# A change to a kernel

A Trainium2 kernel in raw Bass. Each change is traced through the code before it is run; then its result is given, and at the end why.

## The inputs

From the reference program:

~~~python
kernel_name = 'mk_conv_seq_d4_conv_nchw1024_r4_b827c9'
~~~

The reference program's inputs, by name, type and shape:

~~~text
x: float32 [1, 256, 32, 32]
L0_conv_mask: float32 [1, 4, 8, 8]
L0_conv_w1: float32 [64, 64, 1, 1]
L0_conv_w2: float32 [64, 16, 3, 3]
L0_conv_w3: float32 [256, 16, 1, 1]
L1_conv_w1: float32 [64, 256, 1, 1]
L1_conv_gn1_scale: float32 [64]
L1_conv_gn1_bias: float32 [64]
L1_conv_w_off: float32 [27, 64, 3, 3]
L1_conv_b_off: float32 [27]
L1_conv_w2: float32 [64, 64, 3, 3]
L1_conv_gn2_scale: float32 [64]
L1_conv_gn2_bias: float32 [64]
L1_conv_w3: float32 [256, 64, 1, 1]
L1_conv_gn3_scale: float32 [256]
L1_conv_gn3_bias: float32 [256]
L2_conv_w1: float32 [64, 256, 1, 1]
L2_conv_b1: float32 [64]
L2_conv_w_off: float32 [18, 64, 3, 3]
L2_conv_b_off: float32 [18]
L2_conv_w2: float32 [64, 64, 3, 3]
L2_conv_b2: float32 [64]
L2_conv_w3: float32 [256, 64, 1, 1]
L2_conv_b3: float32 [256]
L3_conv_theta_w: float32 [16, 256]
L3_conv_theta_b: float32 [16]
L3_conv_phi_w: float32 [16, 256]
L3_conv_phi_b: float32 [16]
L3_conv_g_w: float32 [16, 256]
L3_conv_g_b: float32 [16]
L3_conv_w_w: float32 [256, 16]
L3_conv_w_b: float32 [256]
L3_conv_bn_gamma: float32 [256]
L3_conv_bn_beta: float32 [256]
~~~

## The kernel

This version passes the check below. Parts that the changes do not touch are left out, as marked.

~~~python
from contextlib import ExitStack
import concourse.bass as bass
from concourse import mybir
F32 = mybir.dt.float32
F32R = mybir.dt.float32r
I32 = mybir.dt.int32
ALU = mybir.AluOpType
ACT = mybir.ActivationFunctionType
P = 128
C = 256
CT = C // P
H = W = 32
N = H * W
HALF = N // 2
TILES = N // P
ROWS = P // W
HID = 64
TAPS = 9
TAPSETS = 6
PAIRS = TAPS // 2
CORNERS = 4
PATCH = CORNERS * HID
PW = W + 2
GROUPS0 = 4
G0 = HID // GROUPS0
D = 16
EPS = 1e-5
MAGIC = 1.5 * 2.0 ** 23
SLOT = 32
RUN = N // P
RING = 5
TPAD = H
FIRST = [("w1c", CT * G0), ("w1m", CT * GROUPS0), ("mask", 64), ("w2c", TAPSETS * G0),
         ("w2m", GROUPS0), ("w3c", HID), ("w3m", GROUPS0), ("ident", P)]
SECOND = [("g2", P), ("g8", P), ("base", 3 * TILES * TAPS),
          ("b1w1", CT * HID), ("b1off", TAPS * 27), ("b1boff", 27), ("b1w2", 5 * HID), ("b1w3", C),
          ("gn1s", 1), ("gn1b", 1), ("gn2s", 1), ("gn2b", 1), ("gn3s", CT), ("gn3b", CT),
          ("b2w1", CT * HID), ("b2off", TAPS * 18), ("b2boff", 18), ("b2w2", 5 * HID), ("b2w3", C),
          ("b2b1", 1), ("b2b2", 1), ("b2b3", CT),
          ("pgw", CT * 2 * D), ("pgb", 2 * D), ("thw", CT * D), ("thb", 1), ("www", C),
          ("bns", CT), ("bnb", CT)]
B_C1 = 0
B_OM = 2
B_W4 = 3
B_OFF = 4
B_ST = 4
B_ST1 = 6
B_C3 = 4
def width(fields):
    return sum(n for _, n in fields)
def conv_chain(nc, x_in, first_in, second_in, wb_in, out):
    with ExitStack() as ctx:
        def sb(name, shape, dt=F32):
            return ctx.enter_context(nc.sbuf_tensor(name, shape, dt))
        def sem(name):
            return ctx.enter_context(nc.semaphore(name))
        x0 = sb("x0", [P, CT, N])
        x1 = sb("x1", [P, CT, N])
        x2 = sb("x2", [P, CT, N])
        x3 = sb("x3", [P, CT, N])
        yo = sb("yo", [P, CT, N])
        first = sb("first", [P, width(FIRST)])
        second = sb("second", [P, width(SECOND)])
        fld = {}
# ... lines 65 to 69 left out
        ident = fld["ident"]
# ... lines 71 to 76 left out
        feat = sb("feat", [HID, N + RUN])
        split = sb("split", [P, PW, PW], F32R)
        offw = [sb(f"offw{b}", [P, TAPS, 4, SLOT], F32R) for b in range(2)]
        om_sb = sb("om_sb", [2 * SLOT, N])
        m0 = sb("m0", [P, N])
        hid = [sb(f"hid{b}", [HID, N]) for b in range(3)]
        feat_t = sb("feat_t", [P, RUN + 1, HID])
        bias_pos = [sb(f"bias_pos{b}", [P, 3, TILES, TAPS]) for b in range(2)]
        pos = sb("pos", [P, 3, TILES * TAPS])
# ... lines 86 to 90 left out
        sig = sb("sig", [P, TILES * TAPS])
        hat_m = sb("hat_m", [P, 2, TILES * TAPS])
        idx = [sb(f"idx{b}", [P, TILES * TAPS], I32) for b in range(2)]
        G = sb("G", [P, RING, TAPS, PATCH])
        GW = sb("GW", [P, 2, CORNERS, TAPS, HID])
        sT = sb("sT", [P, PAIRS + 1, N])
        st = sb("st", [P, CT, 2, 6])
        mv = sb("mv", [P, CT, 2])
        gm = sb("gm", [P, CT, 2])
# ... lines 100 to 103 left out
        zeros = sb("zeros", [TPAD, P])
# ... lines 105 to 109 left out
        ps = ctx.enter_context(nc.psum_tensor("ps", [P, 8, 512], F32))
        table = [nc.dram_tensor(f"table{b}", (TPAD + N, PATCH), F32, kind="Internal").ap()
# ... lines 112 to 125 left out
        s_omA, s_omD = sem("s_omA"), sem("s_omD")
# ... lines 127 to 143 left out
        s_hat, s_sig, s_w4 = sem("s_hat"), sem("s_sig"), sem("s_w4")
        s_gather = [[sem(f"s_gather{b}_{t}") for t in range(TILES)] for b in range(2)]
        s_gw = sem("s_gw")
        s_st = sem("s_st")
        s_sT = sem("s_sT")
        s_pgm, s_pg = sem("s_pgm"), sem("s_pg")
        s_thm, s_th = sem("s_thm"), sem("s_th")
        s_mtm, s_mt, s_atm, s_at = sem("s_mtm"), sem("s_mt"), sem("s_atm"), sem("s_at")
        s_wy, s_fin, s_yo, s_out = sem("s_wy"), sem("s_fin"), sem("s_yo"), sem("s_out")
        block = ctx.enter_context(nc.Block())
        def half(ap, h):
            return ap[:, h * HALF:(h + 1) * HALF]
        def interior(h, upper):
            p0, r0 = (HID, 0) if upper else (0, 1)
            r0 += h * H // 2
            return pad[p0:p0 + HID, r0:r0 + H // 2, 1:1 + W]
        def half_rows(h):
            return slice(1 + h * H // 2, 1 + (h + 1) * H // 2)
        def as_rows(ap):
            return ap.rearrange("p (y x) -> p y x", x=W)
        def quarter(m, h):
            return ps[:, B_C3 + 2 * m + h, :]
        QUARTERS = [(h, m) for h in range(2) for m in range(CT)]
        def table_view(tab, row, side):
            return tab[row:row + N, side * P:(side + 1) * P].rearrange("(p j) e -> p j e", j=RUN)
        def table_source():
            ap = feat_t[:, 0:RUN, :]
            return bass.AP(ap.tensor, ap.offset, [list(ap.ap[0]), [HID, RUN], [1, 2 * HID]])
        @block.sync
        def _(sp):
            sp.dma_start(first[:], first_in).then_inc(s_first, 16)
            sp.dma_start(x0[:, 1, :], x_in[1]).then_inc(s_x[1], 16)
            sp.dma_start(second[:], second_in).then_inc(s_second, 16)
            sp.dma_start(at_w[D:D + 1, :], wb_in).then_inc(s_wb, 16)
            sp.wait_ge(s_zero, 1)
            for b in range(2):
                sp.dma_start(table[b][0:TPAD, 0:P], zeros[:]).then_inc(s_tab[b], 16)
                sp.dma_start(table[b][N:N + TPAD, P:PATCH], zeros[:]).then_inc(s_tab[b], 16)
            for b in range(2):
                sp.wait_ge(s_ftA, b + 1)
                sp.wait_ge(s_ftD, b + 1)
                sp.dma_start(table_view(table[b], TPAD, 0), table_source()).then_inc(s_tab[b], 16)
            for q, (h, m) in enumerate(QUARTERS):
                if q % 2 == 0:
                    sp.wait_ge(s_yo, q + 1)
                    sp.dma_start(half(out[m], h), half(yo[:, m, :], h)).then_inc(s_out, 16)
            sp.wait_ge(s_out, 16 * len(QUARTERS))
        @block.gpsimd
        def _(pool):
# ... lines 193 to 205 left out
            pool.tensor_copy(mask[:].rearrange("p (y r x) -> p y r x", r=4, x=W),
                             mask_x[:, :, None, :].to_broadcast([P, 8, 4, W])).then_inc(s_mask, 1)
            def power(norm, p, m):
                pool.wait_ge(s_var, norm)
                pool.tensor_tensor(rstd[0:p, 0:m], var[0:p, 0:m], half_neg[0:p, 0:m],
                                   ALU.pow).then_inc(s_pow, 1)
            def gathers(b):
                pool.wait_ge(s_idx, b + 1)
                pool.wait_ge(s_tab[b], 64)
                for t in range(TILES):
                    done = b * TILES + t
                    if done >= RING:
                        pool.wait_ge(s_gw, done - RING + 1)
                    for k in range(TAPS):
                        n = t * TAPS + k
                        pool.indirect_dma_start(
                            out=G[:, done % RING, k, :], out_offset=None, in_=table[b],
                            in_offset=bass.IndirectOffsetOnAxis(ap=idx[b][:, n:n + 1], axis=0),
                        ).then_inc(s_gather[b][t], 16)
            power(1, HID, 1)
            gathers(0)
# ... lines 227 to 231 left out
        def _(dve):
            steps = [0]
            def then(ins):
                steps[0] += 1
                ins.then_inc(s_d, 1)
                dve.wait_ge(s_d, steps[0])
            def channel_stats(norm, p, m):
                for i in range(m):
                    then(dve.bn_aggr(mv[0:p, i, :], st[0:p, i, :, :].rearrange("p a b -> p (a b)")))
                for i in range(m):
                    ins = dve.scalar_tensor_tensor(out=mv[0:p, i, 1:2], in0=mv[0:p, i, 0:1],
                                                   scalar=mv[0:p, i, 0:1], in1=mv[0:p, i, 1:2],
                                                   op0=ALU.mult, op1=ALU.add)
                    ins.then_inc(s_mv, 1) if i == m - 1 else then(ins)
            def scale_bias(norm, p, m, stats, gamma, beta):
                dve.wait_ge(s_pow, norm)
                then(dve.tensor_tensor(sc[0:p, 0:m], rstd[0:p, 0:m], gamma, ALU.mult))
                then(dve.tensor_tensor(nb[0:p, 0:m], stats, sc[0:p, 0:m], ALU.mult))
                dve.tensor_tensor(nb[0:p, 0:m], beta, nb[0:p, 0:m], ALU.subtract).then_inc(s_sb, 1)
                dve.wait_ge(s_sb, norm)
            def group_norm(norm, p, m, gamma, beta):
                dve.wait_ge(s_gm, norm)
                then(dve.tensor_copy(gm[0:p, 0:m, :],
                                     ps[0:p, B_OM, 0:2 * m].rearrange("p (m s) -> p m s", s=2)))
                then(dve.tensor_tensor(var[0:p, 0:m], gm[0:p, 0:m, 0], gm[0:p, 0:m, 0], ALU.mult))
                then(dve.tensor_tensor(var[0:p, 0:m], gm[0:p, 0:m, 1], var[0:p, 0:m], ALU.subtract))
                dve.tensor_scalar(var[0:p, 0:m], var[0:p, 0:m], EPS, None, ALU.add).then_inc(s_var, 1)
                scale_bias(norm, p, m, gm[0:p, 0:m, 0], gamma, beta)
# ... lines 260 to 276 left out
            for h in range(2):
                dve.wait_ge(s_c1[0], h + 1)
                then(dve.tensor_tensor(half(m0, h), ps[:, B_C1 + h, :], half(mask, h), ALU.mult))
                for upper in range(2):
                    p0 = HID * upper
                    dve.scalar_tensor_tensor(out=interior(h, upper),
                                             in0=as_rows(half(m0[p0:p0 + HID], h)), scalar=0.0,
                                             in1=as_rows(half(mask[p0:p0 + HID], h)),
                                             op0=ALU.max, op1=ALU.mult).then_inc(s_pad[0], 1)
            dve.wait_ge(s_second, 16)
            base = fld["base"].rearrange("p (a t k) -> p a t k", a=3, k=TAPS)
            for b in range(2):
                bo = fld[f"b{b + 1}boff"].rearrange("p (a k) -> p a k", k=TAPS)
                n = (3 - b) * TAPS
                for a in range(3 - b):
                    dve.tensor_tensor(bias_pos[b][:, a], base[:, a],
                                      bo[:, a, None, :].to_broadcast([P, TILES, TAPS]),
                                      ALU.add).then_inc(s_bpos, 1)
                w = fld[f"b{b + 1}off"].rearrange("p (t o) -> p t o", o=n)
                then(dve.tensor_copy(offw[b][:, :, 0, 0:n], w))
# ... lines 297 to 308 left out
            def split_image(b):
                for h in range(2):
                    rows = slice(1 + h * H // 2, 1 + (h + 1) * H // 2)
                    src = as_rows(half(feat, h))
                    dve.wait_ge(s_pad[b], h + 1)
                    hi = split[0:HID, rows, 1:1 + W]
                    dve.tensor_copy(hi, src).then_inc(s_hi[b], 1)
                    dve.wait_ge(s_hi[b], h + 1)
                    dve.tensor_tensor(split[HID:P, rows, 1:1 + W], src, hi.bitcast(F32),
                                      ALU.subtract).then_inc(s_lo[b], 1)
            def sampling(b):
                axes = 3 - b
                dve.wait_ge(s_tr, b + 1)
                dve.tensor_copy(feat_t[:, RUN, :], ps[:, B_C1 + 1, 0:HID]).then_inc(s_ftD, 1)
                dve.wait_ge(s_omc, 2 * b + 2)
                dve.tensor_copy(half(om_sb, 1), ps[0:2 * SLOT, B_OFF + 1, :]).then_inc(s_omD, 1)
                dve.wait_ge(s_om, b + 1)
                if b:
                    dve.wait_ge(s_w4, 1)
                if not b:
                    dve.wait_ge(s_bpos, 5)
                om = ps[:, B_OM, :].rearrange("p (t s o) -> p t s o", s=2, o=SLOT)
                out_pos = pos[:, 0:axes].rearrange("p a (t k) -> p t a k", k=TAPS)
                for part, other in enumerate((bias_pos[b][:, 0:axes].rearrange("p a t k -> p t a k"),
                                              out_pos)):
                    dve.tensor_tensor(
                        out_pos, om[:, :, part, 0:axes * TAPS].rearrange("p t (a k) -> p t a k", k=TAPS),
                        other, ALU.add).then_inc(s_pos, 1)
                    dve.wait_ge(s_pos, 2 * b + part + 1)
                then(dve.tensor_scalar(low[:], pos[:, 0:2], -0.5, 0.0, ALU.add, ALU.max))
                then(dve.tensor_scalar(low[:], low[:], MAGIC, MAGIC + W - 2, ALU.add, ALU.min))
                then(dve.tensor_scalar(row_y[:], low[:, 1], MAGIC - TPAD // W, float(W), ALU.subtract, ALU.mult))
                dve.scalar_tensor_tensor(out=idx[b][:], in0=low[:, 0], scalar=MAGIC, in1=row_y[:],
                                         op0=ALU.subtract, op1=ALU.add).then_inc(s_idx, 1)
                dve.scalar_tensor_tensor(out=dist[:], in0=low[:], scalar=MAGIC, in1=pos[:, 0:2],
                                         op0=ALU.subtract, op1=ALU.subtract).then_inc(s_dist, 1)
                dve.wait_ge(s_hat, b + 1)
                hy = hat[:, :, 1, :]
                if b == 0:
                    dve.wait_ge(s_sig, 1)
                    then(dve.tensor_tensor(hat_m[:], hat[:, :, 1, :],
                                           sig[:, None, :].to_broadcast([P, 2, TILES * TAPS]), ALU.mult))
                    hy = hat_m[:]
                w4 = ps[:, B_W4, 0:TILES * TAPS * CORNERS].rearrange("p (n y x) -> p n y x", x=2, y=2)
                hx = hat[:, :, 0, :]
                dve.tensor_tensor(
                    w4, hx.rearrange("p r n -> p n r")[:, :, None, :].to_broadcast([P, TILES * TAPS, 2, 2]),
                    hy.rearrange("p r n -> p n r")[:, :, :, None].to_broadcast([P, TILES * TAPS, 2, 2]),
                    ALU.mult).then_inc(s_w4, 1)
                dve.wait_ge(s_w4, b + 1)
            def weigh(b):
                for t in range(TILES):
                    done = b * TILES + t
                    dve.wait_ge(s_gather[b][t], 16 * TAPS)
                    if done >= 2:
                        dve.wait_ge(s_st, done - 1)
                    n = TAPS * CORNERS
                    w = ps[:, B_W4, t * n:(t + 1) * n]
                    dve.tensor_tensor(
                        GW[:, t % 2].rearrange("p c k e -> p k c e"),
                        G[:, done % RING].rearrange("p k (c e) -> p k c e", e=HID),
                        w.rearrange("p (k c) -> p k c", c=CORNERS)[:, :, :, None]
                        .to_broadcast([P, TAPS, CORNERS, HID]), ALU.mult).then_inc(s_gw, 1)
            for h in range(2):
                dve.wait_ge(s_c1[1], h + 1)
                then(dve.bn_stats(st[0:HID, 0, h, :], ps[0:HID, B_C1 + h, :]))
# ... lines 375 to 421 left out
        def _(act):
# ... lines 423 to 427 left out
            def features(b, scale, bias):
                for h in range(2):
                    act.activation(half(feat, h), ps[0:HID, B_C1 + h, :], ACT.Relu,
                                   scale=scale, bias=bias).then_inc(s_pad[b], 1)
            def sampling(b):
                act.wait_ge(s_tr, b + 1)
                act.activation(feat_t[:, 0:RUN, :], ps[:, B_C1, :].rearrange("p (j e) -> p j e", e=HID),
                               ACT.Copy).then_inc(s_ftA, 1)
                act.wait_ge(s_ftA, b + 1)
                act.wait_ge(s_ftD, b + 1)
                act.dma_start(table_view(table[b], 0, 1), table_source()).then_inc(s_tab[b], 16)
                act.wait_ge(s_omc, 2 * b + 1)
                act.activation(half(om_sb, 0), ps[0:2 * SLOT, B_OFF, :], ACT.Copy).then_inc(s_omA, 1)
                if b == 0:
                    act.wait_ge(s_pos, 2)
                    act.activation(sig[:], pos[:, 2], ACT.Sigmoid).then_inc(s_sig, 1)
                act.wait_ge(s_dist, b + 1)
                for r in range(2):
                    act.activation(absd[:, r], dist[:], ACT.Abs, bias=float(r)).then_inc(s_abs, 1)
                act.wait_ge(s_abs, 2 * b + 2)
                act.activation(hat[:], absd[:], ACT.Relu, scale=-1.0, bias=1.0).then_inc(s_hat, 1)
            def samples(b):
                for t in range(TILES):
                    done = b * TILES + t
                    act.wait_ge(s_st, done + 1)
                    act.activation(sT[:, 0:PAIRS, t * P:(t + 1) * P],
                                   ps[:, B_ST + t % 2, :].rearrange("p (q n) -> p q n", n=P),
                                   ACT.Copy).then_inc(s_sT, 1)
                    act.activation(sT[0:HID, PAIRS, t * P:(t + 1) * P], ps[0:HID, B_ST1 + t % 2, 0:P],
                                   ACT.Copy).then_inc(s_sT, 1)
            act.wait_ge(s_sb, 1)
            features(1, sc[0:HID, 0:1], nb[0:HID, 0:1])
            sampling(0)
            samples(0)
            act.wait_ge(s_sb, 2)
            for h in range(2):
                act.activation(half(hid[1], h), ps[0:HID, B_C1 + h, :], ACT.Relu,
                               scale=sc[0:HID, 0:1], bias=nb[0:HID, 0:1]).then_inc(s_hid[1], 1)
            for q, (h, m) in enumerate(QUARTERS):
                act.wait_ge(s_t[1], q + 1)
# ... lines 468 to 494 left out
        def _(pe):
            def conv1(b, weights, src):
                m = weights.shape[2]
                for h in range(2):
                    for t in range(CT):
                        mm = pe.matmul(ps[0:m, B_C1 + h, :], weights[:, t, :], half(src[:, t, :], h),
                                       start=(t == 0), stop=(t == CT - 1))
                    mm.then_inc(s_c1[b], 1)
            def tapsets():
                return [(P, 0, kx) for kx in range(3)] + [(HID, 2, kx) for kx in range(3)]
            def residual(src):
                for h, m in QUARTERS:
                    pe.matmul(quarter(m, h), ident, half(src[:, m, :], h), start=True, stop=False)
            def conv3(b, weights, start):
                for h in range(2):
                    pe.wait_ge(s_hid[b], h + 1)
                    for m in range(CT):
                        pe.matmul(quarter(m, h), weights[:, m * P:(m + 1) * P], half(hid[b], h),
                                  start=start, stop=True).then_inc(s_c3[b], 1)
            def group_stats(norm, p, m, matrix):
                pe.wait_ge(s_mv, norm)
                pe.matmul(ps[0:p, B_OM, 0:2 * m], matrix[0:p, 0:p],
                          mv[0:p, 0:m, :].rearrange("p m s -> p (m s)"),
                          start=True, stop=True).then_inc(s_gm, 1)
            def features(b):
                pe.wait_ge(s_pad[b + 1], 2)
                for j in range(RUN + 1):
                    tr = pe.transpose(ps[:, B_C1 + j // RUN, (j % RUN) * HID:(j % RUN + 1) * HID],
                                      feat[:, j:j + (P - 1) * RUN + 1:RUN], ident[0:HID, 0:HID])
                tr.then_inc(s_tr, 1)
                pe.wait_ge(s_offw, b + 1)
                pe.wait_ge(s_lo[b + 1], 2)
                for h in range(2):
                    for k in range(TAPS):
                        r = h * H // 2 + k // 3
                        om = pe.matmul(ps[:, B_OFF + h, :],
                                       offw[b][:, k].rearrange("p s o -> p (s o)"),
                                       split[:, r:r + H // 2, k % 3:k % 3 + W],
                                       start=(k == 0), stop=(k == TAPS - 1))
                    om.then_inc(s_omc, 1)
                for t in range(TILES):
                    if t == 0:
                        pe.wait_ge(s_omA, b + 1)
                    if t == TILES // 2:
                        pe.wait_ge(s_omD, b + 1)
                    om = pe.transpose(ps[:, B_OM, t * 2 * SLOT:(t + 1) * 2 * SLOT],
                                      om_sb[:, t * P:(t + 1) * P], ident[0:2 * SLOT, 0:2 * SLOT])
                om.then_inc(s_om, 1)
            def deform(b, weights):
                w = weights.rearrange("p (q o) -> p q o", o=HID)
                def contract(t):
                    pe.wait_ge(s_sT, 2 * (b * TILES + t + 1))
                    for q in range(PAIRS + 1):
                        p = P if q < PAIRS else HID
                        mm = pe.matmul(ps[0:HID, B_C1 + t // 4, t % 4 * P:(t % 4 + 1) * P], w[0:p, q, :],
                                       sT[0:p, q, t * P:(t + 1) * P], start=(q == 0), stop=(q == PAIRS))
                    if t % 4 == 3:
                        mm.then_inc(s_c2[b + 1], 1)
                for t in range(TILES):
                    done = b * TILES + t
                    pe.wait_ge(s_gw, done + 1)
                    if done >= 2:
                        pe.wait_ge(s_sT, 2 * (done - 1))
                    for q in range(PAIRS + 1):
                        k = 2 * q
                        n = min(2, TAPS - k)
                        dst = ps[:, B_ST + t % 2, q * P:(q + 1) * P] if n == 2 else ps[0:HID, B_ST1 + t % 2, 0:P]
                        for c in range(CORNERS):
                            mm = pe.matmul(dst, GW[:, t % 2, c, k:k + n, :].rearrange("p k e -> p (k e)"),
                                           ident, is_transpose=True, start=(c == 0), stop=(c == CORNERS - 1))
                    mm.then_inc(s_st, 1)
                    if t:
                        contract(t - 1)
                contract(TILES - 1)
# ... lines 569 to 574 left out
            for h in range(2):
                for e, (p, r, kx) in enumerate(tapsets()):
                    r0 = r + h * H // 2
                    mm = pe.matmul(ps[0:HID, B_OM + h, :], w2bd[0:p, e].rearrange("p g o -> p (g o)"),
                                   pad[0:p, r0:r0 + H // 2, kx:kx + W],
                                   start=(e == 0), stop=(e == TAPSETS - 1))
                mm.then_inc(s_c2[0], 1)
            conv3(0, w3bd[:].rearrange("p g o -> p (g o)"), False)
            pe.wait_ge(s_xa[0], 2)
            pe.wait_ge(s_xd[0], 2)
            pe.wait_ge(s_second, 16)
            conv1(1, fld["b1w1"].rearrange("p (t o) -> p t o", o=HID), x1)
            group_stats(1, HID, 1, fld["g2"])
            features(0)
            deform(0, fld["b1w2"])
            group_stats(2, HID, 1, fld["g2"])
            conv3(1, fld["b1w3"][0:HID], True)
            group_stats(3, P, CT, fld["g8"])
            pe.wait_ge(s_xa[1], 4)
            conv1(2, fld["b2w1"].rearrange("p (t o) -> p t o", o=HID), x2)
            features(1)
            deform(1, fld["b2w2"])
            residual(x2)
            conv3(2, fld["b2w3"][0:HID], False)
            pgw = fld["pgw"].rearrange("p (t e) -> p t e", e=2 * D)
# ... lines 600 to 627 left out
def constants():
# ... lines 629 to 636 left out
    base = np.zeros((P, 3, TILES, TAPS), np.float32)
    t = np.arange(TILES)[None, :, None]
    base[:, 0] = (p % W)[:, None, None] + k % 3 - 1 + 0 * t
    base[:, 1] = (p // W)[:, None, None] + ROWS * t + k // 3 - 1
    return {"w1m": w1m, "w2m": wm, "w3m": wm, "ident": np.eye(P, dtype=np.float32),
            "g2": np.kron(np.eye(P // 2), np.full((2, 2), 1 / 2)).astype(np.float32),
            "g8": np.kron(np.eye(P // 8), np.full((8, 8), 1 / 8)).astype(np.float32),
            "base": base}
def pack(fields, parts):
    import numpy as np
    packed = np.zeros((P, width(fields)), np.float32)
    at = 0
    for name, n in fields:
        a = parts[name]
        a = a.reshape(a.shape[0], -1)
        packed[:a.shape[0], at:at + a.shape[1]] = a
        at += n
    return packed
def lay_out(i):
    import numpy as np
    def col(v):
        return v.reshape(-1, P).T
    def twice(v):
        return np.concatenate([v, v]).reshape(P, 1)
    def tapsets(w):
        top = w[:, :, 0, :].transpose(1, 2, 0)
        mid = w[:, :, 1, :].transpose(1, 2, 0)
        low = w[:, :, 2, :].transpose(1, 2, 0)
        return np.concatenate([np.concatenate([top, low], 1), np.concatenate([mid, np.zeros_like(low)], 1)], 0)
    def taps(w):
        return np.tile(w.reshape(w.shape[0], HID, TAPS).transpose(1, 2, 0), (2, 1, 1))
    def channels(w):
        return w.reshape(w.shape[0], CT, P).transpose(2, 1, 0)
    def pairs(w):
        w = w.reshape(HID, HID, TAPS).transpose(2, 1, 0)
        w = np.concatenate([w, np.zeros_like(w[:1])], 0)
        return w.reshape(PAIRS + 1, P, HID).transpose(1, 0, 2)
    def rows(v):
        return np.broadcast_to(v.reshape(1, -1), (P, v.size))
# ... lines 676 to 682 left out
    parts.update({
        "w1c": w1, "mask": np.tile(np.repeat(m, G0, 0), (2, 1)), "w2c": w2, "w3c": w3,
        "b1w1": channels(i["L1_conv_w1"].reshape(HID, C)), "b1off": taps(i["L1_conv_w_off"]),
        "b1boff": rows(i["L1_conv_b_off"]), "b1w2": pairs(i["L1_conv_w2"]),
        "b1w3": i["L1_conv_w3"].reshape(C, HID).T,
        "gn1s": twice(i["L1_conv_gn1_scale"]), "gn1b": twice(i["L1_conv_gn1_bias"]),
        "gn2s": twice(i["L1_conv_gn2_scale"]), "gn2b": twice(i["L1_conv_gn2_bias"]),
        "gn3s": col(i["L1_conv_gn3_scale"]), "gn3b": col(i["L1_conv_gn3_bias"]),
        "b2w1": channels(i["L2_conv_w1"].reshape(HID, C)), "b2off": taps(i["L2_conv_w_off"][xy]),
# ... lines 692 to 697 left out
        "www": i["L3_conv_w_w"].T, "bns": col(i["L3_conv_bn_gamma"]), "bnb": col(i["L3_conv_bn_beta"]),
    })
    return {"x": i["x"].reshape(CT, P, N), "first": pack(FIRST, parts), "second": pack(SECOND, parts),
            "w_b": i["L3_conv_w_b"].reshape(1, C)}
def kernel(**inputs):
    import numpy as np
    import concourse.bacc as bacc
    from concourse.bass_utils import run_bass_kernel_spmd as run
    arrays = {f"in_{k}": np.ascontiguousarray(v)
              for k, v in lay_out({k: np.asarray(v) for k, v in inputs.items()}).items()}
    nc = bacc.Bacc("TRN2", target_bir_lowering=False, num_devices=1)
    args = [nc.dram_tensor(k, a.shape, mybir.dt.from_np(a.dtype), kind="ExternalInput").ap()
            for k, a in arrays.items()]
    out = nc.dram_tensor("out", (CT, P, N), F32, kind="ExternalOutput").ap()
    conv_chain(nc, *args, out)
    r = run(nc, [arrays], core_ids=[0])
    return r.results[0]["out"].reshape(1, C, H, W)
~~~

## The check

Each version is built for the chip and then run in the instruction-level simulator with its race detector on. The run must end, and the outputs must be finite and agree with the reference within bounds. A version can fail by a data race, a semaphore race, a deadlock, NaN or inf, wrong values, a read of memory that it has not written, or a refusal by the build. The simulator fills memory that was never written with NaN and refuses most reads of bytes that still belong to an earlier tile.

## Change 1, to the kernel above

~~~diff
--- before.py
+++ after.py
@@ -17,7 +17,12 @@
 HID = 64
 TAPS = 9
 TAPSETS = 6
-PAIRS = TAPS // 2
+DENSE = 2
+GTAPS = TAPS - DENSE
+PAIRS = GTAPS // 2
+CHUNKS = DENSE * TILES
+STEP = CHUNKS // TILES
+SRING = 3
 CORNERS = 4
 PATCH = CORNERS * HID
 PW = W + 2
@@ -32,10 +37,10 @@
 TPAD = H
 FIRST = [("w1c", CT * G0), ("w1m", CT * GROUPS0), ("mask", 64), ("w2c", TAPSETS * G0),
          ("w2m", GROUPS0), ("w3c", HID), ("w3m", GROUPS0), ("ident", P)]
-SECOND = [("g2", P), ("g8", P), ("base", 3 * TILES * TAPS),
-          ("b1w1", CT * HID), ("b1off", TAPS * 27), ("b1boff", 27), ("b1w2", 5 * HID), ("b1w3", C),
+SECOND = [("g2", P), ("g8", P), ("base", 3 * TILES * TAPS), ("dbase", 3 * CHUNKS), ("sel", 3 * DENSE),
+          ("b1w1", CT * HID), ("b1off", TAPS * 27), ("b1boff", 27), ("b1w2", (PAIRS + 1) * HID), ("b1wd", DENSE * HID), ("b1w3", C),
           ("gn1s", 1), ("gn1b", 1), ("gn2s", 1), ("gn2b", 1), ("gn3s", CT), ("gn3b", CT),
-          ("b2w1", CT * HID), ("b2off", TAPS * 18), ("b2boff", 18), ("b2w2", 5 * HID), ("b2w3", C),
+          ("b2w1", CT * HID), ("b2off", TAPS * 18), ("b2boff", 18), ("b2w2", (PAIRS + 1) * HID), ("b2wd", DENSE * HID), ("b2w3", C),
           ("b2b1", 1), ("b2b2", 1), ("b2b3", CT),
           ("pgw", CT * 2 * D), ("pgb", 2 * D), ("thw", CT * D), ("thb", 1), ("www", C),
           ("bns", CT), ("bnb", CT)]
@@ -44,11 +49,11 @@
 B_W4 = 3
 B_OFF = 4
 B_ST = 4
-B_ST1 = 6
+B_D = 6
 B_C3 = 4
 def width(fields):
     return sum(n for _, n in fields)
-def conv_chain(nc, x_in, first_in, second_in, wb_in, out):
+def conv_chain(nc, x_in, first_in, second_in, wb_in, grid_in, out):
     with ExitStack() as ctx:
         def sb(name, shape, dt=F32):
             return ctx.enter_context(nc.sbuf_tensor(name, shape, dt))
@@ -57,8 +62,8 @@
         x0 = sb("x0", [P, CT, N])
         x1 = sb("x1", [P, CT, N])
         x2 = sb("x2", [P, CT, N])
-        x3 = sb("x3", [P, CT, N])
-        yo = sb("yo", [P, CT, N])
+        x3 = x1
+        yo = x0
         first = sb("first", [P, width(FIRST)])
         second = sb("second", [P, width(SECOND)])
         fld = {}
@@ -77,9 +82,9 @@
         feat = sb("feat", [HID, N + RUN])
         split = sb("split", [P, PW, PW], F32R)
         offw = [sb(f"offw{b}", [P, TAPS, 4, SLOT], F32R) for b in range(2)]
-        om_sb = sb("om_sb", [2 * SLOT, N])
+        om_sb = sb("om_sb", [2 * SLOT + 2, N])
         m0 = sb("m0", [P, N])
-        hid = [sb(f"hid{b}", [HID, N]) for b in range(3)]
+        hid = 3 * [sb("hid", [HID, N])]
         feat_t = sb("feat_t", [P, RUN + 1, HID])
         bias_pos = [sb(f"bias_pos{b}", [P, 3, TILES, TAPS]) for b in range(2)]
         pos = sb("pos", [P, 3, TILES * TAPS])
@@ -91,9 +96,20 @@
         sig = sb("sig", [P, TILES * TAPS])
         hat_m = sb("hat_m", [P, 2, TILES * TAPS])
         idx = [sb(f"idx{b}", [P, TILES * TAPS], I32) for b in range(2)]
-        G = sb("G", [P, RING, TAPS, PATCH])
-        GW = sb("GW", [P, 2, CORNERS, TAPS, HID])
-        sT = sb("sT", [P, PAIRS + 1, N])
+        G = sb("G", [P, RING, GTAPS, PATCH])
+        GW = sb("GW", [P, CORNERS, GTAPS, HID])
+        GA = sb("GA", [P, 2, 2, GTAPS, HID])
+        dbias = [sb(f"dbias{b}", [P, 3, DENSE, TILES]) for b in range(2)]
+        sel = sb("sel", [2 * SLOT + 2, DENSE, 3, P])
+        V = sb("V", [P, TILES, DENSE, HID])
+        near_x = sb("near_x", [P, N])
+        hat_x = sb("hat_x", [P, DENSE, N])
+        mod_x = m0
+        pos_y = sb("pos_y", [P, DENSE, N])
+        near_y = sb("near_y", [P, 2, N])
+        hat_y = sb("hat_y", [P, 2, N])
+        S = sb("S", [P, SRING, N])
+        sT = sb("sT", [P, 2, PAIRS + 1, P])
         st = sb("st", [P, CT, 2, 6])
         mv = sb("mv", [P, CT, 2])
         gm = sb("gm", [P, CT, 2])
@@ -144,6 +160,19 @@
         s_hat, s_sig, s_w4 = sem("s_hat"), sem("s_sig"), sem("s_w4")
         s_gather = [[sem(f"s_gather{b}_{t}") for t in range(TILES)] for b in range(2)]
         s_gw = sem("s_gw")
+        s_ga = sem("s_ga")
+        s_grid = sem("s_grid")
+        s_sel = sem("s_sel")
+        s_dbias = sem("s_dbias")
+        s_full = [sem(f"s_full{h}") for h in range(2)]
+        s_free = [sem(f"s_free{h}") for h in range(2)]
+        s_nx = sem("s_nx")
+        s_hx = sem("s_hx")
+        s_hxm = sem("s_hxm")
+        s_ny = sem("s_ny")
+        s_hy = sem("s_hy")
+        s_S = sem("s_S")
+        s_dense = sem("s_dense")
         s_st = sem("s_st")
         s_sT = sem("s_sT")
         s_pgm, s_pg = sem("s_pgm"), sem("s_pg")
@@ -164,6 +193,9 @@
         def quarter(m, h):
             return ps[:, B_C3 + 2 * m + h, :]
         QUARTERS = [(h, m) for h in range(2) for m in range(CT)]
+        def job(b, tap=None, axis=0):
+            first = b * (1 + 3 * DENSE)
+            return first if tap is None else first + 1 + tap * (3 - b) + axis
         def table_view(tab, row, side):
             return tab[row:row + N, side * P:(side + 1) * P].rearrange("(p j) e -> p j e", j=RUN)
         def table_source():
@@ -175,6 +207,7 @@
             sp.dma_start(x0[:, 1, :], x_in[1]).then_inc(s_x[1], 16)
             sp.dma_start(second[:], second_in).then_inc(s_second, 16)
             sp.dma_start(at_w[D:D + 1, :], wb_in).then_inc(s_wb, 16)
+            sp.dma_start(om_sb[2 * SLOT:, :], grid_in).then_inc(s_grid, 16)
             sp.wait_ge(s_zero, 1)
             for b in range(2):
                 sp.dma_start(table[b][0:TPAD, 0:P], zeros[:]).then_inc(s_tab[b], 16)
@@ -216,7 +249,7 @@
                     done = b * TILES + t
                     if done >= RING:
                         pool.wait_ge(s_gw, done - RING + 1)
-                    for k in range(TAPS):
+                    for k in range(GTAPS):
                         n = t * TAPS + k
                         pool.indirect_dma_start(
                             out=G[:, done % RING, k, :], out_offset=None, in_=table[b],
@@ -285,8 +318,15 @@
                                              op0=ALU.max, op1=ALU.mult).then_inc(s_pad[0], 1)
             dve.wait_ge(s_second, 16)
             base = fld["base"].rearrange("p (a t k) -> p a t k", a=3, k=TAPS)
+            dve.tensor_copy(sel[:].rearrange("p d a q -> p (d a) q"),
+                            fld["sel"][0:2 * SLOT + 2, :, None]
+                            .to_broadcast([2 * SLOT + 2, 3 * DENSE, P])).then_inc(s_sel, 1)
+            dbase = fld["dbase"].rearrange("p (a d t) -> p a d t", a=3, d=DENSE)
             for b in range(2):
                 bo = fld[f"b{b + 1}boff"].rearrange("p (a k) -> p a k", k=TAPS)
+                dve.tensor_tensor(dbias[b][:, 0:3 - b], dbase[:, 0:3 - b],
+                                  bo[:, 0:3 - b, GTAPS:, None].to_broadcast([P, 3 - b, DENSE, TILES]),
+                                  ALU.add).then_inc(s_dbias, 1)
                 n = (3 - b) * TAPS
                 for a in range(3 - b):
                     dve.tensor_tensor(bias_pos[b][:, a], base[:, a],
@@ -321,7 +361,7 @@
                 dve.wait_ge(s_tr, b + 1)
                 dve.tensor_copy(feat_t[:, RUN, :], ps[:, B_C1 + 1, 0:HID]).then_inc(s_ftD, 1)
                 dve.wait_ge(s_omc, 2 * b + 2)
-                dve.tensor_copy(half(om_sb, 1), ps[0:2 * SLOT, B_OFF + 1, :]).then_inc(s_omD, 1)
+                dve.tensor_copy(half(om_sb[0:2 * SLOT], 1), ps[0:2 * SLOT, B_OFF + 1, :]).then_inc(s_omD, 1)
                 dve.wait_ge(s_om, b + 1)
                 if b:
                     dve.wait_ge(s_w4, 1)
@@ -356,19 +396,47 @@
                     hy.rearrange("p r n -> p n r")[:, :, :, None].to_broadcast([P, TILES * TAPS, 2, 2]),
                     ALU.mult).then_inc(s_w4, 1)
                 dve.wait_ge(s_w4, b + 1)
+            def operand(dst, b, *which):
+                for h in range(2):
+                    dve.wait_ge(s_full[h], job(b, *which) + 1)
+                    dve.tensor_copy(dst[h], ps[:, B_D + h, :]).then_inc(s_free[h], 1)
+            def dense_tap(b, i):
+                done = b * DENSE + i
+                operand([half(pos_y[:, i], h) for h in range(2)], b, i, 1)
+                dve.wait_ge(s_hx, done + 1)
+                if b == 0:
+                    for h in range(2):
+                        dve.wait_ge(s_free[h], job(b, i, 2) + 1)
+                    dve.tensor_tensor(hat_x[:, i], hat_x[:, i], mod_x[:], ALU.mult).then_inc(s_hxm, 1)
+                    dve.wait_ge(s_hxm, i + 1)
             def weigh(b):
+                Vf = V[:].rearrange("p t d e -> p (t d e)")
+                operand([half(Vf, h) for h in range(2)], b)
+                dense_tap(b, 0)
                 for t in range(TILES):
                     done = b * TILES + t
-                    dve.wait_ge(s_gather[b][t], 16 * TAPS)
+                    if t == 2:
+                        dense_tap(b, 1)
+                    for c in range(STEP * t, STEP * (t + 1)):
+                        cd = b * CHUNKS + c
+                        dve.wait_ge(s_hy, cd + 1)
+                        if cd >= SRING:
+                            dve.wait_ge(s_dense, cd - SRING + 1)
+                        dve.tensor_tensor(S[:, c % SRING], hat_y[:, c % 2], hat_x[:, c // TILES],
+                                          ALU.mult).then_inc(s_S, 1)
+                    dve.wait_ge(s_gather[b][t], 16 * GTAPS)
+                    if done:
+                        dve.wait_ge(s_ga, done)
+                    w = ps[:, B_W4, t * TAPS * CORNERS:(t * TAPS + GTAPS) * CORNERS]
+                    dve.tensor_tensor(
+                        GW[:].rearrange("p c k e -> p k c e"),
+                        G[:, done % RING].rearrange("p k (c e) -> p k c e", e=HID),
+                        w.rearrange("p (k c) -> p k c", c=CORNERS)[:, :, :, None]
+                        .to_broadcast([P, GTAPS, CORNERS, HID]), ALU.mult).then_inc(s_gw, 1)
+                    dve.wait_ge(s_gw, done + 1)
                     if done >= 2:
                         dve.wait_ge(s_st, done - 1)
-                    n = TAPS * CORNERS
-                    w = ps[:, B_W4, t * n:(t + 1) * n]
-                    dve.tensor_tensor(
-                        GW[:, t % 2].rearrange("p c k e -> p k c e"),
-                        G[:, done % RING].rearrange("p k (c e) -> p k c e", e=HID),
-                        w.rearrange("p (k c) -> p k c", c=CORNERS)[:, :, :, None]
-                        .to_broadcast([P, TAPS, CORNERS, HID]), ALU.mult).then_inc(s_gw, 1)
+                    dve.tensor_tensor(GA[:, t % 2], GW[:, 0:2], GW[:, 2:4], ALU.add).then_inc(s_ga, 1)
             for h in range(2):
                 dve.wait_ge(s_c1[1], h + 1)
                 then(dve.bn_stats(st[0:HID, 0, h, :], ps[0:HID, B_C1 + h, :]))
@@ -437,7 +505,7 @@
                 act.wait_ge(s_ftD, b + 1)
                 act.dma_start(table_view(table[b], 0, 1), table_source()).then_inc(s_tab[b], 16)
                 act.wait_ge(s_omc, 2 * b + 1)
-                act.activation(half(om_sb, 0), ps[0:2 * SLOT, B_OFF, :], ACT.Copy).then_inc(s_omA, 1)
+                act.activation(half(om_sb[0:2 * SLOT], 0), ps[0:2 * SLOT, B_OFF, :], ACT.Copy).then_inc(s_omA, 1)
                 if b == 0:
                     act.wait_ge(s_pos, 2)
                     act.activation(sig[:], pos[:, 2], ACT.Sigmoid).then_inc(s_sig, 1)
@@ -446,15 +514,57 @@
                     act.activation(absd[:, r], dist[:], ACT.Abs, bias=float(r)).then_inc(s_abs, 1)
                 act.wait_ge(s_abs, 2 * b + 2)
                 act.activation(hat[:], absd[:], ACT.Relu, scale=-1.0, bias=1.0).then_inc(s_hat, 1)
+            def dense_tap(b, i):
+                done = b * DENSE + i
+                if b:
+                    act.wait_ge(s_S, (i + 1) * TILES)
+                if done:
+                    act.wait_ge(s_hx, done)
+                for h in range(2):
+                    act.wait_ge(s_full[h], job(b, i, 0) + 1)
+                    act.activation(half(near_x, h), ps[:, B_D + h, :], ACT.Abs,
+                                   bias=dbias[b][:, 0, i, 0:1]).then_inc(s_free[h], 1)
+                act.wait_ge(s_free[0], job(b, i, 0) + 1)
+                act.wait_ge(s_free[1], job(b, i, 0) + 1)
+                act.activation(hat_x[:, i], near_x[:], ACT.Relu, scale=-1.0, bias=1.0).then_inc(s_hx, 1)
+                if b == 0:
+                    if i:
+                        act.wait_ge(s_hxm, i)
+                    for h in range(2):
+                        act.wait_ge(s_full[h], job(b, i, 2) + 1)
+                        act.activation(half(mod_x, h), ps[:, B_D + h, :], ACT.Sigmoid,
+                                       bias=dbias[b][:, 2, i, 0:1]).then_inc(s_free[h], 1)
+            def chunks(b, t):
+                todo = range(STEP * t, STEP * (t + 1))
+                for c in todo:
+                    if b * CHUNKS + c >= 2:
+                        act.wait_ge(s_hy, b * CHUNKS + c - 1)
+                    act.activation(near_y[:, c % 2], pos_y[:, c // TILES], ACT.Abs,
+                                   bias=dbias[b][:, 1, c // TILES, c % TILES:c % TILES + 1]).then_inc(s_ny, 1)
+                for c in todo:
+                    cd = b * CHUNKS + c
+                    act.wait_ge(s_ny, cd + 1)
+                    if cd >= 2:
+                        act.wait_ge(s_S, cd - 1)
+                    act.activation(hat_y[:, c % 2], near_y[:, c % 2], ACT.Relu,
+                                   scale=-1.0, bias=1.0).then_inc(s_hy, 1)
             def samples(b):
+                act.wait_ge(s_dbias, 2)
+                dense_tap(b, 0)
+                for h in range(2):
+                    act.wait_ge(s_free[h], job(b, 0, 1) + 1)
+                chunks(b, 0)
                 for t in range(TILES):
                     done = b * TILES + t
+                    if t == 2:
+                        dense_tap(b, 1)
+                        for h in range(2):
+                            act.wait_ge(s_free[h], job(b, 1, 1) + 1)
+                    if t + 1 < TILES:
+                        chunks(b, t + 1)
                     act.wait_ge(s_st, done + 1)
-                    act.activation(sT[:, 0:PAIRS, t * P:(t + 1) * P],
-                                   ps[:, B_ST + t % 2, :].rearrange("p (q n) -> p q n", n=P),
-                                   ACT.Copy).then_inc(s_sT, 1)
-                    act.activation(sT[0:HID, PAIRS, t * P:(t + 1) * P], ps[0:HID, B_ST1 + t % 2, 0:P],
-                                   ACT.Copy).then_inc(s_sT, 1)
+                    act.activation(sT[:, t % 2], ps[:, B_ST + t % 2, :]
+                                   .rearrange("p (q n) -> p q n", n=P), ACT.Copy).then_inc(s_sT, 1)
             act.wait_ge(s_sb, 1)
             features(1, sc[0:HID, 0:1], nb[0:HID, 0:1])
             sampling(0)
@@ -538,30 +648,58 @@
                     if t == TILES // 2:
                         pe.wait_ge(s_omD, b + 1)
                     om = pe.transpose(ps[:, B_OM, t * 2 * SLOT:(t + 1) * 2 * SLOT],
-                                      om_sb[:, t * P:(t + 1) * P], ident[0:2 * SLOT, 0:2 * SLOT])
+                                      om_sb[0:2 * SLOT, t * P:(t + 1) * P], ident[0:2 * SLOT, 0:2 * SLOT])
                 om.then_inc(s_om, 1)
-            def deform(b, weights):
+            def deform(b, weights, dense_weights):
                 w = weights.rearrange("p (q o) -> p q o", o=HID)
+                def bank(h, n):
+                    if n:
+                        pe.wait_ge(s_free[h], n)
+                    return ps[:, B_D + h, :]
+                for h in range(2):
+                    dst = bank(h, job(b))
+                    for t in range(4):
+                        mm = pe.matmul(dst[:, t * P:(t + 1) * P],
+                                       feat[:, (4 * h + t) * P:(4 * h + t + 1) * P],
+                                       dense_weights[0:HID, :], start=True, stop=True)
+                    mm.then_inc(s_full[h], 1)
+                def positions(i):
+                    for axis in range(3 - b):
+                        for h in range(2):
+                            pe.matmul(bank(h, job(b, i, axis)), sel[:, i, axis, :], half(om_sb, h),
+                                      start=True, stop=True).then_inc(s_full[h], 1)
+                def dense(c):
+                    pe.wait_ge(s_S, b * CHUNKS + c + 1)
+                    for h in range(2):
+                        mm = pe.matmul(ps[0:HID, B_C1 + h, :], V[:, c % TILES, c // TILES, :],
+                                       half(S[:, c % SRING], h), start=(c == 0), stop=False)
+                    mm.then_inc(s_dense, 1)
                 def contract(t):
-                    pe.wait_ge(s_sT, 2 * (b * TILES + t + 1))
+                    pe.wait_ge(s_sT, b * TILES + t + 1)
                     for q in range(PAIRS + 1):
-                        p = P if q < PAIRS else HID
-                        mm = pe.matmul(ps[0:HID, B_C1 + t // 4, t % 4 * P:(t % 4 + 1) * P], w[0:p, q, :],
-                                       sT[0:p, q, t * P:(t + 1) * P], start=(q == 0), stop=(q == PAIRS))
-                    if t % 4 == 3:
+                        mm = pe.matmul(ps[0:HID, B_C1 + t // 4, t % 4 * P:(t % 4 + 1) * P], w[:, q, :],
+                                       sT[:, t % 2, q], start=False, stop=(q == PAIRS))
+                    if t >= TILES - 2:
                         mm.then_inc(s_c2[b + 1], 1)
+                if b == 0:
+                    pe.wait_ge(s_grid, 16)
+                    pe.wait_ge(s_sel, 1)
+                positions(0)
                 for t in range(TILES):
                     done = b * TILES + t
-                    pe.wait_ge(s_gw, done + 1)
+                    if t == 1:
+                        positions(1)
+                    for c in range(STEP * t, STEP * (t + 1)):
+                        dense(c)
+                    pe.wait_ge(s_ga, done + 1)
                     if done >= 2:
-                        pe.wait_ge(s_sT, 2 * (done - 1))
+                        pe.wait_ge(s_sT, done - 1)
                     for q in range(PAIRS + 1):
-                        k = 2 * q
-                        n = min(2, TAPS - k)
-                        dst = ps[:, B_ST + t % 2, q * P:(q + 1) * P] if n == 2 else ps[0:HID, B_ST1 + t % 2, 0:P]
-                        for c in range(CORNERS):
-                            mm = pe.matmul(dst, GW[:, t % 2, c, k:k + n, :].rearrange("p k e -> p (k e)"),
-                                           ident, is_transpose=True, start=(c == 0), stop=(c == CORNERS - 1))
+                        k = min(2 * q, GTAPS - 2)
+                        for c in range(2):
+                            mm = pe.matmul(ps[:, B_ST + t % 2, q * P:(q + 1) * P],
+                                           GA[:, t % 2, c, k:k + 2, :].rearrange("p k e -> p (k e)"),
+                                           ident, is_transpose=True, start=(c == 0), stop=(c == 1))
                     mm.then_inc(s_st, 1)
                     if t:
                         contract(t - 1)
@@ -586,14 +724,14 @@
             conv1(1, fld["b1w1"].rearrange("p (t o) -> p t o", o=HID), x1)
             group_stats(1, HID, 1, fld["g2"])
             features(0)
-            deform(0, fld["b1w2"])
+            deform(0, fld["b1w2"], fld["b1wd"])
             group_stats(2, HID, 1, fld["g2"])
             conv3(1, fld["b1w3"][0:HID], True)
             group_stats(3, P, CT, fld["g8"])
             pe.wait_ge(s_xa[1], 4)
             conv1(2, fld["b2w1"].rearrange("p (t o) -> p t o", o=HID), x2)
             features(1)
-            deform(1, fld["b2w2"])
+            deform(1, fld["b2w2"], fld["b2wd"])
             residual(x2)
             conv3(2, fld["b2w3"][0:HID], False)
             pgw = fld["pgw"].rearrange("p (t e) -> p t e", e=2 * D)
@@ -638,10 +776,20 @@
     t = np.arange(TILES)[None, :, None]
     base[:, 0] = (p % W)[:, None, None] + k % 3 - 1 + 0 * t
     base[:, 1] = (p // W)[:, None, None] + ROWS * t + k // 3 - 1
+    dbase = np.zeros((P, 3, DENSE, TILES), np.float32)
+    dbase[:, 0] = (GTAPS + np.arange(DENSE))[None, :, None] % 3 - 1 - (p % W)[:, None, None]
+    dbase[:, 1] = ((GTAPS + np.arange(DENSE))[None, :, None] // 3 - 1 - (p // W)[:, None, None]
+                   - ROWS * np.arange(TILES)[None, None, :])
+    sel = np.zeros((P, DENSE, 3), np.float32)
+    for i in range(DENSE):
+        for axis in range(3):
+            sel[[axis * TAPS + GTAPS + i, SLOT + axis * TAPS + GTAPS + i], i, axis] = 1
+            if axis < 2:
+                sel[2 * SLOT + axis, i, axis] = 1
     return {"w1m": w1m, "w2m": wm, "w3m": wm, "ident": np.eye(P, dtype=np.float32),
             "g2": np.kron(np.eye(P // 2), np.full((2, 2), 1 / 2)).astype(np.float32),
             "g8": np.kron(np.eye(P // 8), np.full((8, 8), 1 / 8)).astype(np.float32),
-            "base": base}
+            "base": base, "dbase": dbase, "sel": sel}
 def pack(fields, parts):
     import numpy as np
     packed = np.zeros((P, width(fields)), np.float32)
@@ -667,9 +815,11 @@
         return np.tile(w.reshape(w.shape[0], HID, TAPS).transpose(1, 2, 0), (2, 1, 1))
     def channels(w):
         return w.reshape(w.shape[0], CT, P).transpose(2, 1, 0)
+    def dense(w):
+        return w.reshape(HID, HID, TAPS)[:, :, GTAPS:].transpose(1, 2, 0)
     def pairs(w):
-        w = w.reshape(HID, HID, TAPS).transpose(2, 1, 0)
-        w = np.concatenate([w, np.zeros_like(w[:1])], 0)
+        w = w.reshape(HID, HID, TAPS).transpose(2, 1, 0)[:GTAPS]
+        w = np.concatenate([w[:-1], np.zeros_like(w[:1]), w[-1:]], 0)
         return w.reshape(PAIRS + 1, P, HID).transpose(1, 0, 2)
     def rows(v):
         return np.broadcast_to(v.reshape(1, -1), (P, v.size))
@@ -684,6 +834,7 @@
         "w1c": w1, "mask": np.tile(np.repeat(m, G0, 0), (2, 1)), "w2c": w2, "w3c": w3,
         "b1w1": channels(i["L1_conv_w1"].reshape(HID, C)), "b1off": taps(i["L1_conv_w_off"]),
         "b1boff": rows(i["L1_conv_b_off"]), "b1w2": pairs(i["L1_conv_w2"]),
+        "b1wd": dense(i["L1_conv_w2"]), "b2wd": dense(i["L2_conv_w2"]),
         "b1w3": i["L1_conv_w3"].reshape(C, HID).T,
         "gn1s": twice(i["L1_conv_gn1_scale"]), "gn1b": twice(i["L1_conv_gn1_bias"]),
         "gn2s": twice(i["L1_conv_gn2_scale"]), "gn2b": twice(i["L1_conv_gn2_bias"]),
@@ -698,7 +849,8 @@
         "www": i["L3_conv_w_w"].T, "bns": col(i["L3_conv_bn_gamma"]), "bnb": col(i["L3_conv_bn_beta"]),
     })
     return {"x": i["x"].reshape(CT, P, N), "first": pack(FIRST, parts), "second": pack(SECOND, parts),
-            "w_b": i["L3_conv_w_b"].reshape(1, C)}
+            "w_b": i["L3_conv_w_b"].reshape(1, C),
+            "grid": np.stack([np.arange(N) % W, np.arange(N) // W]).astype(np.float32)}
 def kernel(**inputs):
     import numpy as np
     import concourse.bacc as bacc
~~~

### Trace

1. Hunks in order.
- Constants: `DENSE`=2, `GTAPS`=7, `PAIRS`=3, `CHUNKS`=16, `STEP`=2, `SRING`=3.
- Fields: `dbase`, `sel`, `b1wd`, `b2wd` added; `b1w2`/`b2w2` are now 4*HID. `B_D`=6 replaces `B_ST1`=6.
- Aliases: `x3 = x1`, `yo = x0`, one `hid` for all three, `mod_x = m0`.
- Buffers: `om_sb` grows to 66 rows; `G` and `GW` shrink; `sT` becomes two slots; `GA`, `dbias`, `sel`, `V`, `near_x`, `hat_x`, `pos_y`, `near_y`, `hat_y`, `S` are new.
- Semaphores: 15 new ones, among them `s_full[h]`, `s_free[h]`, `s_S`, `s_dense`, `s_ga`. `job()` numbers the uses of banks 6 and 7.
- SP loads the grid. Pool gathers 7 taps. DVE builds `sel`, `dbias`, `S`, `GW`, `GA`.
- ACT gains `dense_tap` and `chunks`; it copies each tile once into `sT`.
- PE gains the V products, `positions`, `dense`; `contract` uses `start=False`; `s_c2` fires at t=6 and t=7.
- Host: `dbase`, `sel`, `dense`, `pairs`, `grid`. `constants` and `lay_out` are partly left out.

2. Space. Removed bytes per partition: 16384 (`x3`, `yo`), 8192 (`hid`), 10240 (`G`), 11264 (`GW`), 16384 (`sT`), which is 62464. Added: `GA` 7168, `sel` 3072, `V` 4096, `near_x` 4096, four of 8192, `S` 12288, `dbias` 384, about 0.7 KiB of fields, near 64600. Net growth is about 2 KiB; the full total cannot be formed from the printed lines.

3. Weights against slots. PE takes `k = min(2 * q, GTAPS - 2)`: 0, 2, 4, 5. The last pair is taps 5 and 6. `pairs` gives `[w[:-1], zeros, w[-1:]]`, so pairs (0,1), (2,3), (4,5), (zero,6). Tap 5 is not counted twice. `sT[:, t % 2, q]` is written on all 128 partitions.

4. Dense mathematics. `sel` adds row `axis*9+7+i`, the row 32 rows on, and, for axis 0 and 1, grid row 64+axis. `dbase` subtracts `p % W`, or `p // W + 4*t`. So `relu(1-|.|)` is the bilinear weight of source pixel t*128+p. `V` is laid out (t d e): matmul t of half h puts 128 columns (d e) at t*128, which agrees. The contraction has K=66 on both operands, which is legal for TensorE.

5. Does `start=(c == 0)` once per bank suffice? `dense(0)` writes all 512 columns of banks 0 and 1 on partitions 0 to 63, so by the `has_written` bits alone later `start=False` writes accumulate, as the Trainium skill's PSUM page describes for a matmul without `first_mm`. The interleaved transposes go to banks 4 and 5, whose bits are separate. The earlier readers of banks 0 and 1 are ACT's and DVE's `feat_t` copies; ACT waits on `s_ftA` before its hats, DVE consumes `s_hy`, and PE waits on `s_S`. Ordered.

6. Ring checks. `GW` is rewritten after `dve.wait_ge(s_ga, done)`. `GA[t%2]` waits `s_st` >= done-1. `S` slot cd%3 waits `s_dense` >= cd-2, the reader of cd-3. `hat_y[c%2]` waits `s_S` >= cd-1, the reader of cd-2. `near_y` waits `s_hy` >= cd-1. Bank 4+t%2 is reused after `s_sT` >= done-1, the copy of done-2. No overwrite comes early.

7. The `job` handshake for b=0. `job(0)`=0 (V), `job(0,0,axis)`=1,2,3, `job(0,1,axis)`=4,5,6. Before each write but job 0's PE runs `pe.wait_ge(s_free[h], n)` with n the job number, and each reader waits `s_full` >= n+1. Job 0 is freed by DVE, 1 by ACT, 2 by DVE, 3 by ACT. Only one use is outstanding per bank, so no wait can be met by the wrong increment. For b=1, `job(1)`=7, equal to the seven frees of b=0. The numbers agree; the question left is where in each program the readers stand.

8. First tap, b=0. PE issues V (`s_full`=1). DVE, after `sampling(0)`, copies it (`s_free`=1). PE writes axis 0; ACT's `dense_tap(0, 0)` reads it (`s_free`=2). PE writes axis 1; DVE copies `pos_y` (3). PE writes axis 2; ACT's sigmoid reads it (4). DVE multiplies `hat_x` after `s_free` >= 4. ACT runs `chunks(0, 0)`, making `s_hy`=2. This part runs.

9. Trip t=0. DVE makes S0 and S1, then `GW`, then `GA` (`s_ga`=1). PE runs `dense(0)`, `dense(1)`, waits `s_ga` >= 1, transposes, `s_st`=1. ACT runs `chunks(0, 1)`, whose chunks 2 and 3 need `s_S` >= 1 and 2, then waits `s_st` >= 1 and makes `s_sT`=1. All are met.

10. Trip t=1 on PE. The first statement is `if t == 1: positions(1)`. Axis 0, job 4: `s_free[0]` and `s_free[1]` are 4, so both halves are written and `s_full` is 5. Axis 1, job 5: `bank(0, 5)` waits `s_free[0]` >= 5. Who gives the fifth increment? The reader of tap 1, axis 0 is ACT's `act.wait_ge(s_full[h], job(b, i, 0) + 1)` followed by the `near_x` activation in `dense_tap(0, 1)`. DVE reads only axis 1 and V. No other printed line increments `s_free`.

11. When does ACT reach that call? In `samples`, `if t == 2: dense_tap(b, 1)`. Before it stands ACT's whole trip t=1: `chunks(0, 2)`, then `act.wait_ge(s_st, done + 1)` with done=1, so `s_st` >= 2.

12. Who makes `s_st`=2? PE's `mm.then_inc(s_st, 1)` at the end of the transposes of t=1. These stand after `positions(1)` in the same PE program, behind the blocked wait `s_free[0]` >= 5. The 64-deep queue only pulls weight loads ahead; matmuls stay in program order per the Trainium skill's TensorE page, and here the wait itself comes first. So PE waits for ACT's t=2 work, and ACT waits for PE's t=1 transposes.

13. Could `chunks(0, 2)` stop ACT even earlier, or something else release the circle? Chunks 4 and 5 need `s_S` >= 3 and 4. DVE at t=1 makes S2, and S3 after `s_dense` >= 1, which `dense(0)` gave. So ACT does reach the `s_st` wait. DVE finishes `GA` of t=1 (`s_ga`=2) and enters `dense_tap(0, 1)` at t=2, where `operand` waits `s_full[0]` >= 6. PE has given 5. All three engines stand still, whatever the timing. Pool and SP increment none of `s_free`, `s_st` and `s_full`.

14. Remaining places. With `x3 = x1`, the final writes come after x2 was made from x1; the writers are in left-out lines. `yo = x0` is written at the end. `hid[1]` and `hid[2]` are written after later PE results, hence after the earlier `conv3` reads. `mod_x = m0` is written by ACT long after block 0's mask products, through `s_pad[0]` and the PE chain. `dbias` is guarded by `s_dbias` >= 2, the grid by `s_grid`, `sel` by `s_sel`. No earlier fault appears.

15. Weighing. The circle of steps 10 to 13 is met in the first deformable layer on every schedule: PE at `s_free[0]` >= 5, ACT at `s_st` >= 2, DVE at `s_full[0]` >= 6. A build refusal for space is possible only through unseen totals, and the printed growth is small. The forecast is a hang.

Verdict before the run: it deadlocks (chance of passing: 3 in 100).

### Result

The version deadlocked.

~~~text
DeadlockException: Deadlock detected!
simulate(): machine quiescent with 43 timeline(s) still parked — deadlock:
  core 0 I-1333: parked on SemWait { wait: SyncWait { sync_type: semaphore, id: 186, ant_name: Some("s_free0"), wait_mode: sem_ge_imm, wait_value: Some(5), wait_reg: None }, receive_overhead_ns: 29 }
  core 0 I-242: parked on SemWait { wait: SyncWait { sync_type: semaphore, id: 179, ant_name: Some("s_gw"), wait_mode: sem_ge_imm, wait_value: Some(3), wait_reg: None }, receive_overhead_ns: 8 }
  core 0 I-576: parked on SemWait { wait: SyncWait { sync_type: semaphore, id: 184, ant_name: Some("s_full0"), wait_mode: sem_ge_imm, wait_value: Some(6), wait_reg: None }, receive_overhead_ns: 7 }
[cut]
~~~

## Why change 1 failed

Another version passed the same check. Against the failing version:

~~~diff
--- before.py
+++ after.py
@@ -672,13 +672,14 @@
                     pe.wait_ge(s_S, b * CHUNKS + c + 1)
                     for h in range(2):
                         mm = pe.matmul(ps[0:HID, B_C1 + h, :], V[:, c % TILES, c // TILES, :],
-                                       half(S[:, c % SRING], h), start=(c == 0), stop=False)
+                                       half(S[:, c % SRING], h), start=(c == 0),
+                                       stop=(c == CHUNKS - 1 and h == 0))
                     mm.then_inc(s_dense, 1)
                 def contract(t):
                     pe.wait_ge(s_sT, b * TILES + t + 1)
                     for q in range(PAIRS + 1):
                         mm = pe.matmul(ps[0:HID, B_C1 + t // 4, t % 4 * P:(t % 4 + 1) * P], w[:, q, :],
-                                       sT[:, t % 2, q], start=False, stop=(q == PAIRS))
+                                       sT[:, t % 2, q], start=False, stop=(t == TILES - 1 and q == PAIRS))
                     if t >= TILES - 2:
                         mm.then_inc(s_c2[b + 1], 1)
                 if b == 0:
@@ -687,7 +688,7 @@
                 positions(0)
                 for t in range(TILES):
                     done = b * TILES + t
-                    if t == 1:
+                    if t == 2:
                         positions(1)
                     for c in range(STEP * t, STEP * (t + 1)):
                         dense(c)
~~~

The printed part of the message gives three parked waits with their values; the code joins those on `s_free0` and `s_full0` to an ACT wait that is not printed. At `if t == 1: positions(1)` PE fills job 4 (tap 1, axis 0). For job 5 it runs `bank(0, 5)`, which parks on `s_free0` at 5. The fifth increment comes from ACT's `near_x` activation in `dense_tap(0, 1)`. ACT calls that only at `if t == 2`, after `act.wait_ge(s_st, done + 1)` of t=1 asks for `s_st` >= 2. PE raises `s_st` to 2 with the transposes of t=1, which stand behind its parked wait.

DVE has finished trip 1 and parks in `operand` on `s_full0` at `job(0, 1, 1) + 1` = 6, with 5 given. Pool parks on `s_gw` at 3 (tile 7, 7 - 5 + 1), with 2 given. The instruction ids do not name engines, so matching them is likely; ACT's own entry is not in the printed part.

The repair, `if t == 2: positions(1)`, puts the t=1 transposes first. `s_st` reaches 2, so ACT reaches its tap 1 code and frees job 4, and PE can then fill job 5, for which DVE waits. This cures the order. The diff also changes `stop` flags in `dense` and `contract`; they alter no semaphore wait or increment, so they cannot open this circle. The rule comes from the code: a semaphore wait holds back everything after it in that engine's program. A chip would hang too: the Trainium skill's "Debugging Trainium Hangs" lists unsatisfiable semaphore waits as a cause (not run).

The trace in hindsight. The forecast was right, by the real cause. Steps 10 to 12 decided it; step 15's parked values, PE at 5 and DVE at 6, match the message.

Two details are false and harmless. Step 6 says "`S` slot cd%3", but the code has `S[:, c % SRING]`. With 16 chunks, layer two restarts at slot 0, last used by chunk 15, so its wait at 14 does not cover that reader; DVE's `dve.wait_ge(s_tr, b + 1)` in `sampling(1)` does, since PE raises `s_tr` to 2 only after all of layer one's `dense` calls.

Step 10 says "No other printed line increments `s_free`". The sigmoid into `mod_x` does too, but needs `s_full` >= 7 for tap 1 and follows `near_x`.

Step 14 rested on left-out lines for `x3`, `yo` and `hid[2]`. The failing run does not test them. The build went through, so space was no obstacle.

To carry over. When several engines hand over a few PSUM banks in numbered turns inside a pipelined loop, list for each turn the trip at which producer and consumer stand, and check that the consumer's earlier waits need nothing behind the producer's wait.
